# A change to a kernel

A Trainium2 kernel in Tile. Each change is traced through the code before it is run; then its result is given, and at the end why.

## The inputs

From the reference program:

~~~python
kernel_name = 'mk_conv_seq_d2_conv_nchw64_a5f704'
~~~

The reference program's inputs, by name, type and shape:

~~~text
x: float32 [8, 64, 64, 64]
L0_conv_wq: float32 [64, 64]
L0_conv_bq: float32 [64]
L0_conv_wk: float32 [64, 64]
L0_conv_bk: float32 [64]
L0_conv_wv: float32 [64, 64]
L0_conv_bv: float32 [64]
L1_conv_move1: float32 [1, 64, 1, 1]
L1_conv_w1: float32 [64, 64, 1, 1]
L1_conv_cb1: float32 [64]
L1_conv_gamma1: float32 [64]
L1_conv_beta1: float32 [64]
L1_conv_rm1: float32 [64]
L1_conv_rv1: float32 [64]
L1_conv_move3: float32 [1, 64, 1, 1]
L1_conv_w3: float32 [64, 64, 3, 3]
L1_conv_cb3: float32 [64]
L1_conv_gamma3: float32 [64]
L1_conv_beta3: float32 [64]
L1_conv_rm3: float32 [64]
L1_conv_rv3: float32 [64]
L1_conv_move5: float32 [1, 64, 1, 1]
L1_conv_w5: float32 [64, 64, 5, 5]
L1_conv_cb5: float32 [64]
L1_conv_gamma5: float32 [64]
L1_conv_beta5: float32 [64]
L1_conv_rm5: float32 [64]
L1_conv_rv5: float32 [64]
L1_conv_gw: float32 [64, 16]
L1_conv_gb: float32 [64]
~~~

## The kernel

This version passes the check below. Parts that the changes do not touch are left out, as marked.

~~~python
from contextlib import ExitStack
import concourse.bass as bass
import concourse.tile as tile
from concourse import mybir
from concourse._compat import with_exitstack
from concourse.masks import make_identity
F32 = mybir.dt.float32
BF16 = mybir.dt.bfloat16
I32 = mybir.dt.int32
AF = mybir.ActivationFunctionType
ALU = mybir.AluOpType
AX = mybir.AxisListType
PSUM = bass.MemoryType.PSUM
P = 128
C = 64
HH = 64
N = HH * HH
KS = (1, 3, 5)
QB = 512
NQ = N // QB
NK = N // P
ROWS = QB // HH
SPLIT = [slice(0, 224), slice(224, QB)]
H = C
BN_EPS = 1e-5
TAPS = [[(r, c) for r in range(k) for c in range(k)] for k in KS]
FIRST = [0, 1, 10, 35]
DRAM_TILES = (5, 11, 17, 23)
LOW, HIGH = 1e-20, 1e20
@with_exitstack
def conv_seq_kernel(ctx, tc, x, wq, wk, wv, vecs, w1, w3, w5, wtap, gw, out):
# ... lines 32 to 34 left out
    of = out.rearrange("b c h w -> (b c) (h w)")
    img = [slice(0, C), slice(C, P)]
    cp = ctx.enter_context(tc.tile_pool(name="const", bufs=1))
    xp = ctx.enter_context(tc.tile_pool(name="xp", bufs=2))
    bp = ctx.enter_context(tc.tile_pool(name="blocks", bufs=10))
    ep = ctx.enter_context(tc.tile_pool(name="ep", bufs=5))
    fp = ctx.enter_context(tc.tile_pool(name="fp", bufs=1))
    sm = ctx.enter_context(tc.tile_pool(name="small", bufs=2))
    dp = ctx.enter_context(tc.tile_pool(name="dram", bufs=2, space=bass.MemoryType.DRAM))
    ps_s = ctx.enter_context(tc.tile_pool(name="ps_s", bufs=2, space=PSUM))
    ps_a = ctx.enter_context(tc.tile_pool(name="ps_a", bufs=1, space=PSUM))
    ps_m = ctx.enter_context(tc.tile_pool(name="ps_m", bufs=2, space=PSUM))
    def m_tile(name):
        return ps_m.tile([P, QB], F32, tag="m", name=name)
    def x_tile(name):
        return xp.tile([P, N], F32, tag="x", name=f"x_{name}")
    def load_x(name, rows, queues=(nc.sync,)):
        xt = x_tile(name)
        for c in range(4):
            cols = bass.ts(c, N // 4)
            queues[c % len(queues)].dma_start(out=xt[:, cols], in_=xf[rows, cols])
        return xt
    wq_s = cp.tile([P, P], F32, tag="wq", name="wq_s")
    wk_s = cp.tile([P, P], F32, tag="wk", name="wk_s")
    wv_s = cp.tile([P, P], F32, tag="wv", name="wv_s")
    gw_s = cp.tile([P, P], F32, tag="gw", name="gw_s")
    vec = cp.tile([P, 21], F32, tag="vec", name="vec")
    w_all = xp.tile([P, 35 * C], F32, tag="x", name="w_all")
    w_tap = xp.tile([P, FIRST[3], C], F32, tag="v", name="w_tap")
    nc.scalar.dma_start(out=wq_s, in_=wq)
    nc.sync.dma_start(out=wk_s, in_=wk)
    nc.gpsimd.dma_start(out=vec, in_=vecs)
    xt = load_x("0", slice(0, P), (nc.sync, nc.scalar, nc.sync, nc.sync))
    nc.scalar.dma_start(out=wv_s, in_=wv)
    taps = [slice(0, C), slice(C, 10 * C), slice(10 * C, 35 * C)]
    def load_weights():
        nc.vector.memset(w_all[:, 0:1], 0.0)
        for n in (0, 1, 2):
            for h in range(2):
                nc.sync.dma_start(
                    out=w_all[img[h], taps[n]], in_=(w1, w3, w5)[n].rearrange("o i a b -> o (i a b)")
                )
        for h in range(2):
            nc.sync.dma_start(out=w_tap[img[h]], in_=wtap)
        nc.sync.dma_start(out=gw_s, in_=gw)
    move, cb, gamma = vec[:, 0:3], vec[:, 3:6], vec[:, 6:9]
    beta, rm, rv = vec[:, 9:12], vec[:, 12:15], vec[:, 15:18]
    bq_s, bv_s, gb_s = vec[:, 18:19], vec[:, 19:20], vec[:, 20:21]
    ones = cp.tile([P, P], F32, tag="ones", name="ones")
    nc.vector.memset(ones, 1.0)
    ident = cp.tile([P, P], F32, tag="ident", name="ident")
    make_identity(nc, ident)
    wu = cp.tile([P, P], F32, tag="wu", name="wu")
    nc.gpsimd.memset(wu, 0.0)
    rec = cp.tile([P, 8], F32, tag="rec", name="rec")
    fit = cp.tile([P, 2, n_pairs * (NQ + 1)], F32, tag="fit", name="fit")
    lim = cp.tile([P, 3], F32, tag="lim", name="lim")
    nc.vector.memset(lim[:, 0:1], -LOW)
    nc.vector.memset(lim[:, 1:2], HIGH)
    wt = cp.tile([P, FIRST[3], C], BF16, tag="wt", name="wt")
    wc = {
        k: cp.tile([P, k + 3, k * C], BF16, tag=f"wc{k}", name=f"wc{k}") for k in KS[1:]
# ... lines 97 to 99 left out
    sy = [[]] + [
        [
            cp.tile([P, HH + k - 1, HH + k - 1], BF16, tag=f"s{k}", name=f"s{k}")
# ... lines 103 to 110 left out
    mm = cp.tile([P, P], F32, tag="mm", name="mm")
    kb = cp.tile([P, 1], F32, tag="kb", name="kb")
    bv2 = cp.tile([P, 1], F32, tag="bv2", name="bv2")
    ngb = cp.tile([P, 1], F32, tag="ngb", name="ngb")
    inv = cp.tile([P, 3], F32, tag="inv", name="inv")
    def warm(n):
        t = ps_s.tile([P, 2, QB], F32, tag="s", name="warm")[:, 0, :]
        for _ in range(n):
            nc.tensor.matmul(t[:, 0:P], ones, ones, start=True, stop=True)
    def projection():
        t = m_tile("mm_p")
        nc.tensor.matmul(t[:, 0:P], wq_s, wk_s, start=True, stop=True)
        nc.vector.tensor_copy(mm, t[:, 0:P])
    def key_bias():
        t = m_tile("kb_p")
        nc.tensor.matmul(t[:, 0:1], wk_s, bq_s, start=True, stop=True)
        nc.vector.tensor_copy(kb, t[:, 0:1])
    def vectors():
        nc.vector.tensor_scalar(inv, rv, BN_EPS, None, ALU.add)
        nc.vector.tensor_scalar(bv2, bv_s, 2.0, None, ALU.mult)
        nc.vector.tensor_scalar(ngb, gb_s, -1.0, None, ALU.mult)
        nc.scalar.activation(inv, inv, AF.Sqrt)
        nc.scalar.activation(lim[:, 2:3], ones[:, 0:1], AF.Exp)
    sf = cp.tile([P, 3], F32, tag="sf", name="sf")
    nm = cp.tile([P, 3], F32, tag="nm", name="nm")
    def weight_mean(n):
        one = slice(n, n + 1)
        nc.vector.tensor_reduce(nm[:, one], w_all[:, taps[n]], AX.X, ALU.add, negate=True)
        nc.vector.tensor_scalar(nm[:, one], nm[:, one], 1.0 / (C * KS[n] ** 2), None, ALU.mult)
    def weight_scale(n):
        one = slice(n, n + 1)
        nc.vector.tensor_reduce(
            sf[:, one], w_all[:, taps[n]], AX.X, ALU.add, apply_absolute_value=True
        )
        nc.vector.tensor_scalar(sf[:, one], sf[:, one], 1.0 / (C * KS[n] ** 2), None, ALU.mult)
    scale = cp.tile([P, 3], F32, tag="scale", name="scale")
    frac = cp.tile([P, 3], F32, tag="frac", name="frac")
    sh3 = cp.tile([P, 3], F32, tag="sh3", name="sh3")
    shift = cp.tile([P, 1], F32, tag="shift", name="shift")
    def norms():
        nc.vector.reciprocal(inv, inv)
        nc.vector.tensor_tensor(inv, inv, gamma, ALU.mult)
        nc.vector.tensor_tensor(scale, inv, sf, ALU.mult)
        for i, (n, f) in enumerate(((1, 1 / 24), (2, 1 / 360), (2, 1 / 45))):
            nc.vector.tensor_scalar(frac[:, i : i + 1], scale[:, n : n + 1], f, None, ALU.mult)
        nc.vector.tensor_tensor(sh3, cb, rm, ALU.subtract)
        nc.vector.tensor_tensor(sh3, sh3, inv, ALU.mult)
        nc.vector.tensor_tensor(sh3, sh3, beta, ALU.add)
        nc.vector.tensor_reduce(shift, sh3, AX.X, ALU.add)
    diag = cp.tile([C, 3, C], F32, tag="diag", name="diag")
    nmb = cp.tile([P, 3, C], F32, tag="nmb", name="nmb")
    def mean_rows():
        for n in range(3):
            nc.vector.tensor_scalar(diag[:, n, :], ident[0:C, 0:C], nm[0:C, n : n + 1], None, ALU.mult)
    def mean_rows_out():
        pm = m_tile("nmb_p")
        nc.tensor.matmul(
            pm[:, 0 : 3 * C], ones[0:C, :], diag.rearrange("p n c -> p (n c)"), start=True, stop=True
        )
        nc.vector.tensor_copy(nmb, pm[:, 0 : 3 * C].rearrange("p (n c) -> p n c", c=C))
    def centre(n):
        ws = w_tap[:, FIRST[n] : FIRST[n + 1], :]
        nc.vector.tensor_tensor(
            ws, ws, nmb[:, n : n + 1, :].broadcast_to([P, len(TAPS[n]), C]), ALU.add
        )
    def weight_signs(n):
        nc.scalar.activation(
            wt[:, FIRST[n] : FIRST[n + 1], :], w_tap[:, FIRST[n] : FIRST[n + 1], :], AF.Sign
        )
    def tap_row(k, r):
        at = FIRST[k // 2] + k * r
        return wt[:, at : at + k, :].rearrange("p k c -> p (k c)")
    def weight_combinations(k):
        tt, ts, stt = nc.vector.tensor_tensor, nc.vector.tensor_scalar, nc.vector.scalar_tensor_tensor
        w, g = wc[k], [tap_row(k, r) for r in range(k)]
        e, o = (w[:, k + 1 + i, :] for i in range(2))
        def ones_():
            tt(e, g[0], g[2], ALU.add)
            if k == 5:
                tt(e, e, g[4], ALU.add)
                tt(o, g[1], g[3], ALU.add)
            tt(w[:, 0, :], e, o if k == 5 else g[1], ALU.add)
            tt(w[:, 1, :], e, o if k == 5 else g[1], ALU.subtract)
            if k == 5:
                ts(w[:, 0:2, :], w[:, 0:2, :], 5.0, None, ALU.mult)
        def twos(i, g):
            stt(e, g[k - 1], 4.0, g[k - 3], ALU.mult, ALU.add)
            if k == 5:
                stt(e, e, 4.0, g[0], ALU.mult, ALU.add)
                stt(o, g[3], 4.0, g[1], ALU.mult, ALU.add)
            for f in (2.0, -2.0):
                stt(w[:, i, :], o if k == 5 else g[1], f, e, ALU.mult, ALU.add)
                i += 1
        def ends():
            ts(e, g[0], 15.0 if k == 5 else 1.0, None, ALU.mult)
            ts(o, g[k - 1], -15.0 if k == 5 else 4.0, None, ALU.mult)
        steps = [ones_, lambda: twos(2, g)]
        if k == 5:
            steps.append(lambda: twos(4, g[::-1]))
        return steps + [ends]
    class Pair:
        def __init__(self, name, xt):
            self.name, self.x = name, xt
            self.xs = sm.tile([P, 8], F32, tag="xs", name=f"xs_{name}")
            self.q, self.x2, self.s, self.y1, self.acc = {}, {}, {}, {}, {}
            self.es, self.r, self.joint, self.sc, self.gap, self.t = {}, {}, None, None, None, None
        def tile(self, pool, tag, i, shape=(P, QB), dtype=F32):
            return pool.tile(list(shape), dtype, tag=tag, name=f"{tag}_{self.name}_{i}")
        def mean_part(self, c, cols, scalar=False):
            if scalar:
                junk = sm.tile([P, N // 4], BF16, tag="cl", name=f"mean_{self.name}_{c}")
                nc.scalar.activation(
                    junk[:, 0 : cols.stop - cols.start],
                    self.x[:, cols],
                    AF.Identity,
                    accum_out=self.xs[:, c : c + 1],
                )
            else:
                nc.vector.tensor_reduce(self.xs[:, c : c + 1], self.x[:, cols], AX.X, ALU.add)
        def mean_sum(self, parts=4):
            self.xm = self.tile(sm, "xm", 0, (P, 1))
            nc.vector.tensor_reduce(self.xm, self.xs[:, 0:parts], AX.X, ALU.add)
        def mean_scores(self):
            self.pm = m_tile(f"pm_{self.name}")
            for b in range(2):
                nc.tensor.matmul(
                    self.pm[img[b], 0:1], mm[img[b], img[b]], self.xm[img[b]], start=True, stop=True
                )
        def mean_scores_out(self):
            self.mx = self.tile(sm, "mx", 0, (P, 1))
            nc.vector.tensor_scalar(self.mx, self.pm[:, 0:1], 1.0 / N, None, ALU.mult)
            self.nmx = self.tile(sm, "nmx", 0, (P, 1))
            nc.vector.tensor_scalar(self.nmx, self.pm[:, 0:1], -1.0 / N, None, ALU.mult)
        def value_weights(self):
            self.v = self.tile(xp, "v", 0, (P, NK, P))
            wx = self.wx = self.tile(sm, "wx", 0, (P, C + 1))
            for b in range(2):
                nc.vector.tensor_copy(wx[img[b], 0:C], wv_s[img[b], img[b]])
            nc.vector.tensor_tensor(wx[:, C : C + 1], self.mx, kb, ALU.add)
        def values(self, g, unary=True):
            pv = ps_s.tile([P, 2, QB], F32, tag="s", name=f"pv_{self.name}_{g}")
            w = C + 1
            for i in range(4):
                for h in range(2):
                    for b in range(2):
                        nc.tensor.matmul(
                            pv[img[h], b, i * w : (i + 1) * w],
                            self.x[img[b], bass.ds((4 * g + i) * P + h * H, H)],
# ... lines 259 to 267 left out
            if unary:
                if g == 0:
                    self.eu = self.tile(sm, "eu", 0, (P, 2, NK))
# ... lines 271 to 273 left out
        def unary_part(self, g):
            t = self.tile(sm, "cl", g)
# ... lines 276 to 282 left out
            if g == 0:
                self.vu = t
            else:
                if g == 1:
                    old, self.vu = self.vu, self.tile(fp, "vu", 0)
                else:
                    old = self.vu
                nc.vector.tensor_tensor(self.vu, old, t, ALU.add)
        def unary_sum(self):
            for w in (2 * P, P):
                nc.vector.tensor_tensor(
                    self.vu[:, 0:w], self.vu[:, 0:w], self.vu[:, w : 2 * w], ALU.add
                )
            su = self.tile(sm, "su2", 0, (P, 2))
            nc.vector.tensor_reduce(su, self.eu, AX.X, ALU.add)
            self.eub = self.tile(sm, "cl", "s")[:, 0:P]
            for b in range(2):
                nc.vector.tensor_scalar(self.eub[:, img[b]], ones[:, 0:C], su[:, b : b + 1], None, ALU.mult)
        def unary_end(self):
            po = self.po = m_tile(f"po_{self.name}")
            nc.tensor.matmul(po[:, 0:1], self.vu[:, 0:P], ones[:, 0:1], start=True, stop=True)
            nc.tensor.matmul(po[:, 1:2], self.eub, ones[:, 0:1], start=True, stop=True)
        def unary_out(self):
            su = self.tile(sm, "su", 0, (P, 1))
            nc.vector.reciprocal(su, self.po[:, 1:2])
            self.check(su, n_pairs * NQ + int(self.name))
            self.ou = self.tile(sm, "ou", 0, (P, 1))
            nc.vector.scalar_tensor_tensor(self.ou, self.po[:, 0:1], su, bv2, ALU.mult, ALU.add)
        def shifted_unary(self):
            u = self.tile(sm, "u", 0, (P, 1))
            nc.vector.tensor_tensor(u, self.mx, kb, ALU.add)
            for b in range(2):
                nc.vector.tensor_scalar(wu[img[b], img[b]], ones[img[b], 0:C], u[img[b]], None, ALU.mult)
            us = self.tile(sm, "us", 0, (P, NQ))
            ux = self.tile(sm, "ux", 0, (P, NQ))
            um = self.tile(sm, "um", 0, (P, NQ))
            def logits(nb, again):
                pu = m_tile(f"pu_{self.name}_{nb}_{again}")
                nc.tensor.matmul(pu, wu, self.x[:, bass.ts(nb, QB)], start=True, stop=True)
                return pu
            for nb in range(NQ):
                nc.vector.tensor_reduce(um[:, nb : nb + 1], logits(nb, 0), AX.X, ALU.max)
            top = self.tile(sm, "top", 0, (P, 1))
            nc.vector.tensor_reduce(top, um, AX.X, ALU.max, negate=True)
            for nb in range(NQ):
                one = slice(nb, nb + 1)
                eu = self.tile(sm, "cl", f"e{nb}")
# ... lines 330 to 333 left out
            su = self.tile(sm, "su", 1, (P, 1))
            xu = self.tile(sm, "xu", 0, (P, 1))
# ... lines 336 to 338 left out
            nc.vector.tensor_tensor(xu, xu, su, ALU.mult)
            po = m_tile(f"pw_{self.name}")
            nc.tensor.matmul(po[:, 0:1], wv_s, xu, start=True, stop=True)
            self.ou = self.tile(sm, "ou", 0, (P, 1))
            nc.vector.tensor_tensor(self.ou, po[:, 0:1], bv2, ALU.add)
        def check(self, r, i, sides=(0, 1)):
            w = r.shape[-1]
            for side in sides:
                if w < QB:
                    junk = self.tile(sm, "ck", f"{i}_{side}", (P, 8), BF16)
                else:
                    junk = self.tile(fp, "rc", f"ck_{i}_{side}", dtype=BF16)
# ... lines 351 to 357 left out
                )
        def query_tiles(self, qb, two=None):
            self.pq = (two or misc_banks)(f"pq_{self.name}_{qb}")
        def queries(self, qb, b):
            nc.tensor.matmul(
                self.pq[b][img[b], :],
                mm[img[b], img[b]],
                self.x[img[b], bass.ts(qb, QB)],
                start=True,
                stop=True,
            )
        def queries_out(self, qb):
            q = self.q[qb] = self.tile(sm, "q", qb)
            nc.vector.tensor_scalar(q[img[0]], self.pq[0][img[0]], self.mx[img[0]], None, ALU.subtract)
            nc.scalar.activation(q[img[1]], self.pq[1][img[1]], AF.Identity, bias=self.nmx[img[1]])
        def copy_x(self, qb, row):
            self.xc = self.tile(fp, "xc", qb, (P, SPLIT[1].stop - SPLIT[1].start))
            for b in range(2):
                c = SPLIT[1 - b]
                nc.sync.dma_start(
                    out=self.xc[img[1 - b], 0 : c.stop - c.start],
                    in_=xf[row + b * C : row + b * C + C, qb * QB + c.start : qb * QB + c.stop],
                )
        def split_queries(self, qb, b, h):
            c = SPLIT[h]
            w = c.stop - c.start
            data = self.x[img[b], bass.ts(qb, QB)][:, c] if h == b else self.xc[img[h], 0:w]
            nc.tensor.matmul(
                self.pq[h][img[b], 0:w], mm[img[h], img[h]], data, start=True, stop=True
            )
        def split_queries_out(self, qb):
            q = self.q[qb] = self.tile(sm, "q", qb)
            data = [self.pq[h][:, 0 : c.stop - c.start] for h, c in enumerate(SPLIT)]
            nc.vector.tensor_scalar(q[:, SPLIT[0]], data[0], self.mx, None, ALU.subtract)
            nc.scalar.activation(q[:, SPLIT[1]], data[1], AF.Identity, bias=self.nmx)
        def scores(self, qb, j, neg=None):
            ps = ps_s.tile([P, 2, QB], F32, tag="s", name=f"ps_{self.name}_{qb}_{j}")
            for h in range(2):
                for b in range(2):
                    nc.tensor.matmul(
                        ps[img[h], b, :],
                        self.x[img[b], bass.ds(j * P + h * H, H)],
# ... lines 400 to 403 left out
            if neg is not None:
                for b in range(2):
                    nc.tensor.matmul(ps[:, b, :], ones[img[b], :], neg[img[b], :], start=False, stop=True)
            e = ep.tile([P, 2, QB], F32, tag="e", name=f"e_{self.name}_{qb}_{j}")
            nc.scalar.activation(e, ps, AF.Exp, scale=1.0 / 8.0)
            return e
        def weighted(self, qb, j, e):
            if j == 0:
                self.acc[qb] = acc_banks(f"acc_{self.name}_{qb}")
            for b in range(2):
                for h in range(2):
                    nc.tensor.matmul(
                        self.acc[qb][h][img[b], :],
                        self.v[img[h], j, img[b]],
                        e[img[h], b, :],
                        start=(j == 0),
                        stop=(j == NK - 1),
                    )
        def summed(self, qb, j, e, dram=False):
            if dram and j in DRAM_TILES:
                self.add_in_dram(qb, e, j == DRAM_TILES[0])
            elif j == 0:
                self.first = e
            elif j == 1:
                self.es[qb] = self.tile(sm, "es", qb, (P, 2, QB))
                nc.vector.tensor_tensor(self.es[qb], self.first, e, ALU.add)
            else:
                nc.vector.tensor_tensor(self.es[qb], self.es[qb], e, ALU.add)
        def weighted_out(self, qb, parts=(slice(0, QB),)):
            acc = self.acc[qb]
            self.acc[qb] = [self.tile(fp, f"o{h}", qb) for h in range(2)]
            for c in parts:
                nc.scalar.copy(self.acc[qb][0][:, c], acc[0][:, c])
                nc.vector.tensor_copy(self.acc[qb][1][:, c], acc[1][:, c])
        def add_in_dram(self, qb, e, first=False):
            if first:
                self.sent = self.tile(dp, "es", qb, (4, 32, 4, QB // 2))
            out = self.sent.rearrange("g i q c -> (g i) (q c)")
            e = e.rearrange("p b c -> p (b c)")
            if first:
                nc.gpsimd.dma_start(out=out, in_=e)
            else:
                nc.gpsimd.dma_start(out=out, in_=e, accum_op=ALU.add)
        def send(self, qb):
            self.add_in_dram(qb, self.es.pop(qb))
        def gather(self, qb):
            self.parts = self.tile(ep, "e", f"parts_{qb}", (P, 4, QB // 2))
            for q in range(4):
                nc.sync.dma_start(
                    out=self.parts[32 * q : 32 * q + 32, :, :],
                    in_=self.sent[:, :, q, :].rearrange("g i c -> i g c"),
                )
        def fold_first(self, qb):
            two = [self.parts[:, 2 * i : 2 * i + 2, :] for i in range(2)]
            nc.vector.tensor_tensor(two[0], two[0], two[1], ALU.add)
            self.rc = self.tile(fp, "rc", qb, (P, QB // 2))
        def fold(self, qb):
            parts, f, t = self.parts, self.rc, self.parts[:, 0, :]
            nc.vector.tensor_tensor(f, parts[:, 0, :], parts[:, 1, :], ALU.add)
            nc.vector.transpose(out=t, in_=f)
        def fold_last(self, qb):
            t = self.parts[:, 0, :]
            nc.vector.tensor_reduce(
                rec, t.rearrange("p (k i) -> p k i", i=32), AX.X, ALU.add
            )
            nc.vector.reciprocal(rec, rec)
            nc.vector.transpose(out=self.rc, in_=rec.unsqueeze(2).broadcast_to([P, 8, 32]))
        def spread(self, qb):
            rows = self.tile(dp, "rc", qb, (4, QB // 2))
            nc.sync.dma_start(out=rows, in_=self.rc[0:P:32, :])
            self.r[qb] = self.tile(fp, "r", qb)
            for b in range(2):
                nc.sync.dma_start(
                    out=self.r[qb][img[b], :],
                    in_=rows[2 * b : 2 * b + 2, :].rearrange("s c -> (s c)").unsqueeze(0).broadcast_to([C, QB]),
                )
        def sums_wide(self, qb):
            self.sums_p = m_tile(f"su_{self.name}_{qb}")
            es = self.es.pop(qb)
            for b in range(2):
                nc.tensor.matmul(self.sums_p[img[b], :], ones[:, 0:C], es[:, b, :], start=True, stop=True)
        def reciprocals_wide(self, qb, cols):
            if cols.start == 0:
                self.r[qb] = self.tile(fp, "r", qb)
            for a in range(cols.start, cols.stop, P):
                c = slice(a, min(a + P, cols.stop))
                nc.vector.reciprocal(self.r[qb][:, c], self.sums_p[:, c])
        def added(self, qb, cols=slice(0, QB)):
            if cols.start == 0:
                self.x2[qb] = self.tile(bp, "x2", qb)
            acc = self.acc[qb]
            nc.vector.tensor_tensor(self.x2[qb][:, cols], acc[0][:, cols], acc[1][:, cols], ALU.add)
        def finish(self, qb, cols=slice(0, QB)):
            x2 = self.x2[qb][:, cols]
            nc.vector.tensor_tensor(x2, x2, self.r[qb][:, cols], ALU.mult)
            nc.vector.scalar_tensor_tensor(
                x2, x2, self.ou, self.x[:, bass.ts(qb, QB)][:, cols], ALU.add, ALU.add
            )
        def check_block(self, qb, side):
            self.check(rec, int(self.name) * NQ + qb, (side,))
        def join_blocks(self):
            y = [self.tile(sm, "cl", f"j{p}", (P, 2 * QB), BF16) for p in (P, C)]
            self.joint = y, self.tile(sm, "es", "j", (P, 2 * QB))
            for i in range(2):
                cols = bass.ts(i, QB)
                self.y1[NQ - 2 + i] = [t[:, cols] for t in y]
                self.s[NQ - 2 + i] = self.joint[1][:, cols]
        def signs(self, qb, r0=0, r1=ROWS, copy=nc.sync.dma_start):
            if qb not in self.y1:
                self.y1[qb] = [
                    sm.tile([p, QB], BF16, tag=f"y{p}", bufs=4, name=f"y{p}_{self.name}_{qb}")
                    for p in (P, C)
                ]
            y, cols = self.y1[qb], slice(r0 * HH, r1 * HH)
            nc.scalar.activation(y[0][:, cols], self.x2[qb][:, cols], AF.Sign, bias=move[:, 0:1])
            copy(out=y[1][img[0], cols], in_=y[0][img[1], cols])
        def signs_wide(self, qb, n, r0=0, r1=ROWS, copies=(nc.sync.dma_start,) * 2):
            pad, w = pads[n], HH + KS[n] - 1
            rows = slice(qb * ROWS + r0 + pad, qb * ROWS + r1 + pad)
            nc.scalar.activation(
                sy[n][0][:, rows, pad : pad + HH],
                self.x2[qb][:, r0 * HH : r1 * HH].rearrange("p (h w) -> p h w", w=HH),
                AF.Sign,
                bias=move[:, n : n + 1],
            )
            if copies is not None:
                self.copy_signs(qb, n, r0, r1, copies)
        def copy_tile(self):
            self.sc = self.tile(xp, "v", "sc", (P, W5, W5), BF16)
            self.sc3 = self.tile(xp, "x", "sc3", (C, W3, W3), BF16)
            for t, w, pad in ((self.sc, W5, 2), (self.sc3, W3, 1)):
                for r in (0, w - pad):
                    nc.vector.memset(t[:, r : r + pad, :], 0.0)
        def copy_signs(self, qb, n, r0, r1, copies):
            rows = slice(qb * ROWS + r0 + pads[n], qb * ROWS + r1 + pads[n])
            for b in range(2):
                if self.sc is not None and n == 2:
                    copies[b](out=self.sc[img[1 - b], rows, :], in_=sy[n][0][img[b], rows, :])
                elif self.sc is not None and b == 1:
                    copies[b](out=self.sc3[:, rows, :], in_=sy[n][0][img[b], rows, :])
        def combine(self, k, y, d, f, t):
            tt, stt = nc.vector.tensor_tensor, nc.vector.scalar_tensor_tensor
            w = HH + k - 1
            def pairs(rows, r):
                at = min(r, 2)
                fours = rows[:, r - at : r - at + 8, :].rearrange("p (q f) w -> p q (f w)", f=4)
                return fours[:, :, at * w : (at + 2) * w]
            def one(i, r):
                return f[:, i, :, r * w : r * w + w]
            def ends(f):
                return t[:, 2 * k + 2 : 2 * k + 6, :].rearrange("p (q f) w -> p q (f w)", f=2)
            def plus_minus(i, a, by, b):
                for r in range(2):
                    out, op = t[:, i + 2 * r : i + 2 * r + 2, :], (ALU.add, ALU.subtract)[r]
                    if by is None:
                        tt(out, a, b, op)
                    else:
                        stt(out, a, by, b, ALU.mult, op)
            if k == 5:
                d, d4 = d
                def differences():
                    tt(d, y[:, 0:10, :], y[:, 2:12, :], ALU.subtract)
                    nc.vector.tensor_scalar(d4, d, 4.0, None, ALU.mult)
                def first():
                    tt(f[:, 0], pairs(d, 1), pairs(d4, 3), ALU.subtract)
                    tt(f[:, 1], pairs(d4, 1), pairs(d, 3), ALU.subtract)
                    tt(f[:, 2], pairs(d4, 1), pairs(d4, 3), ALU.subtract)
                def second():
                    stt(f[:, 2], pairs(y, 3), -9.0, f[:, 2], ALU.mult, ALU.add)
                    tt(f[:, 3], pairs(d4, 0), pairs(d4, 4), ALU.add)
                def third():
                    stt(ends(f), pairs(d, 2), -17.0, f[:, 3], ALU.mult, ALU.add)
                    plus_minus(0, one(2, 1), None, one(2, 0))
                def fourth():
                    for r in range(2):
                        stt(
                            t[:, 4 + 2 * r : 6 + 2 * r, :], one(0, 0), 2.0 - 4.0 * r, one(0, 1), ALU.mult, ALU.add
                        )
                    plus_minus(8, one(1, 1), 2.0, one(1, 0))
                return differences, first, second, third, fourth
            def differences():
                tt(d[:, 0:8, :], y[:, 0:8, :], y[:, 2:10, :], ALU.subtract)
                stt(f[:, 0], pairs(y, 1), -4.0, pairs(y, 3), ALU.mult, ALU.add)
                plus_minus(0, one(0, 1), None, one(0, 0))
            def last():
                a = pairs(d, 1)
                for r in range(2):
                    stt(
                        t[:, 4 + 2 * r : 6 + 2 * r, :], a[:, :, 0:w], 4.0 * r - 2.0, a[:, :, w:], ALU.mult, ALU.subtract
                    )
                stt(ends(f), pairs(d, 0), 4.0, pairs(d, 2), ALU.mult, ALU.subtract)
            return differences, last
        def rows5(self, qb):
            y = sy[2][0][:, qb * ROWS : qb * ROWS + 12, :]
            d = [self.tile(fp, f"o{i}", f"d{qb}", (P, 10, W5), BF16) for i in range(2)]
            f = self.tile(fp, "r", f"f{qb}", (P, 4, 2, 2 * W5), BF16)
            self.t5 = self.tile(fp, "t5", qb, (P, 16, W5), BF16)
            self.steps5 = self.combine(5, y, d, f, self.t5)
        def rows3(self, qb):
            y = sy[1][0][:, qb * ROWS : qb * ROWS + 10, :]
            rows = self.tile(fp, "o0", f"d3_{qb}", (P, 14, W3), BF16)
            f = rows[:, 10:14, :].rearrange("p (q f) w -> p q (f w)", q=2).unsqueeze(1)
            d, self.t3 = rows[:, 0:10, :], self.tile(fp, "t3", qb, (P, 12, W3), BF16)
            self.steps3 = self.combine(3, y, d, f, self.t3)
        def row_step(self, qb, k, i):
            if i == 0:
                (self.rows5 if k == 5 else self.rows3)(qb)
            (self.steps5 if k == 5 else self.steps3)[i]()
        def row_copies(self, k):
            if k == 5:
                ec = self.tile(fp, "ec", 0, (P, 4 * W5 + 12 * W3), BF16)
                self.c0 = ec[img[0], 0 : 4 * W5].rearrange("p (r w) -> p r w", w=W5)
                self.c3 = ec[img[0], 4 * W5 :].rearrange("p (r w) -> p r w", w=W3)
                self.c1 = ec[img[1], 0 : 12 * W5].rearrange("p (r w) -> p r w", w=W5)
                nc.sync.dma_start(out=self.c0, in_=self.t5[img[1], 8:12, :])
                for rows in (slice(0, 8), slice(12, 16)):
                    to = slice(0, 8) if rows.start == 0 else slice(8, 12)
                    nc.sync.dma_start(out=self.c1[:, to, :], in_=self.t5[img[0], rows, :])
            else:
                nc.sync.dma_start(out=self.c3, in_=self.t3[img[1]])
# ... lines 624 to 641 left out
        def sum_tile(self, qb):
            return bp.tile([P, QB], F32, tag="sb", bufs=9, name=f"sb_{self.name}_{qb}")
        def gap_column(self):
            if self.gap is None:
                self.gap, self.n_gaps = self.tile(sm, "gap", 0, (P, 2 * NQ)), 0
            self.n_gaps += 1
            return self.gap[:, self.n_gaps - 1 : self.n_gaps]
        def begin_rows(self, qb):
            self.s[qb] = self.sum_tile(qb)
            nc.scalar.activation(self.s[qb], self.z1, AF.Identity, bias=shift, scale=scale[:, 0:1])
        def hold(self, z, i, n, by):
            if self.t is None:
                tile_ = self.tile(fp, "pt", 0, (P, 14, 2 * HH))
                self.t = tile_[:, 0:8, :]
                self.pairs = tile_[:, 8:14, :].rearrange("p (k q) (i w) -> p k q i w", q=2, i=2)
            out = self.t[:, i : i + n, :].rearrange("p n w -> p (n w)")
            nc.scalar.activation(out, z, AF.Identity, scale=frac[:, by : by + 1])
        def join(self, z, i, n):
            out = self.t[:, i : i + n, :].rearrange("p n w -> p (n w)")
            nc.vector.scalar_tensor_tensor(out, z, frac[:, 1:2], out, ALU.mult, ALU.add)
        def sums_of_pairs(self):
            t = self.t.rearrange("p (k s) (q w) -> p k s q w", s=2, w=HH)
            for r, op in enumerate((ALU.add, ALU.subtract)):
                nc.vector.tensor_tensor(
                    self.pairs[:, :, :, r, :], t[:, 0:3, 0], t[:, 0:3, 1], op
                )
        def odd_powers(self):
            for n, by in ((1, 2.0), (2, 0.5)):
                d = self.pairs[:, n, :, 1, :]
                nc.scalar.activation(d, d, AF.Identity, scale=by)
        def end_products(self, qb):
            sv = self.s[qb].rearrange("p (q r) -> p q r", q=2)
            for n, at in ((6, 0), (7, 3 * HH)):
                out = sv[:, :, at : at + HH]
                nc.vector.scalar_tensor_tensor(
                    out, self.t[:, n, :].rearrange("p (q w) -> p q w", w=HH), 6.0, out, ALU.mult, ALU.add
                )
            self.t = None
        def add_pair(self, qb, n):
            sv = self.s[qb].rearrange("p (q i r) -> p q i r", q=2, i=2)
            x = self.pairs[:, n].rearrange("p q i w -> p q (i w)")
            for i, by in enumerate(((-4.0, -4.0), (1.0, 4.0), (1.0, 0.25))[n]):
                gap = dict(accum_out=self.gap_column()) if n == 2 else {}
                out = sv[:, :, i, :]
                nc.vector.scalar_tensor_tensor(out, x, by, out, ALU.mult, ALU.add, **gap)
        def rows(self, qb):
            return qb * ROWS, ROWS, self.y1[qb]
        def joint_rows(self, r0, r1):
            y = [t[:, r0 * HH : r1 * HH] for t in self.joint[0]]
            return N // HH - 2 * ROWS + r0, r1 - r0, y
        def conv_tap(self, rows, z, b, h, n, i, first, last):
            r0, nr, y = rows
            if n == 0:
# ... lines 695 to 725 left out
        def gate_mean(self):
            self.ga = self.tile(sm, "ga", 0, (P, 1))
            nc.vector.tensor_reduce(self.ga, self.gap[:, 0 : self.n_gaps], AX.X, ALU.add)
        def gate(self):
            pg = m_tile(f"pg_{self.name}")
            for b in range(2):
                nc.tensor.matmul(
                    pg[img[b], 0:1], gw_s[img[b], img[b]], self.ga[img[b]], start=True, stop=True
                )
            self.gt = self.tile(sm, "gt", 0, (P, 1))
            nc.scalar.activation(self.gt, pg[:, 0:1], AF.Exp, bias=ngb, scale=-1.0 / N)
            nc.vector.tensor_scalar(self.gt, self.gt, 1.0, None, ALU.add)
            nc.vector.reciprocal(self.gt, self.gt)
        def store(self, qb, rows, queue=nc.sync):
            s = self.s.pop(qb)
            nc.vector.scalar_tensor_tensor(s, s, self.gt, self.x2.pop(qb), ALU.mult, ALU.add)
            queue.dma_start(out=of[rows, bass.ts(qb, QB)], in_=s)
    def mix(q, c, one=None, two=None):
        seqs = {}
        for b in range(2):
            own, copy = [], []
            if q is not None:
                own += ["q", None, None, None]
            if c is not None:
                t1, t3, t5 = [[(n, i) for i in range(KS[n] ** 2)] for n in range(3)]
                half0, half1 = (own, copy) if b == 0 else (copy, own)
                n0 = (35 + len(own)) // 2 - 10 - len(half0)
                early = max(7 - len(half0), 0) if q is not None else 0
                early = min(early, n0)
                half0 += t5[0:early] + t3[0:3] + t1 + t3[3:] + t5[early:n0]
                half1 += t5[n0:]
            seqs[b, b], seqs[b, 1 - b] = own, copy
        if c is not None:
            p, rows = c
            z, name = {}, f"{p.name}_{rows[0]}"
        if q is not None:
            q[0].query_tiles(q[1])
        last = {}
        for key, seq in seqs.items():
            for at, t in enumerate(seq):
                if t not in ("q", None):
                    last[key, t[0]] = at
        begun = set()
        for at in range(max(len(seq) for seq in seqs.values())):
            for (b, h), seq in sorted(seqs.items(), key=lambda item: (item[0][0] != item[0][1], item[0])):
                t = seq[at] if at < len(seq) else None
                if t is None:
                    continue
                if t == "q":
                    q[0].queries(q[1], b)
                    continue
                n, i = t
                if n not in z:
                    z[n] = (one_bank, one, two)[n](f"z{n}_{name}")[0 : max(n, 1)]
                p.conv_tap(rows, z, b, h, n, i, (b, h, n) not in begun, at == last[(b, h), n])
                begun.add((b, h, n))
            if q is not None and at == 3:
                q[0].queries_out(q[1])
            for n in range(2):
                if c is not None and at == max(last[(b, 0), n] for b in range(2)):
                    p.convs_out(rows, z, n)
        if c is not None:
            p.convs_out(rows, z, 2)
    def mix_rows(q, c):
# ... lines 790 to 796 left out
            def products(k, *names):
                return [((k, n), i, 0.25) for n in names for i in range(k)]
            seqs[0] += products(5, 4, 5) + products(3, 4, 5, 0, 1, 2, 3) + [((1,), 0, 1.0)]
            seqs[1] += products(5, 0, 1, 2, 3, 6, 7)
        order = []
        for h, seq in enumerate(seqs):
            at = 0.0
            for t in seq:
# ... lines 805 to 807 left out
        if q is not None:
            q[0].query_tiles(q[1])
        left, acc, banks5, ends = {}, None, None, None
        for o in order:
            left[o[3][0]] = left.get(o[3][0], 0) + 1
        for _, h, b, (n, i, _) in order:
            if n == ("q",):
                q[0].split_queries(q[1], b, h)
            elif n == (1,):
                if left[n] == 2:
                    p.z1 = m_tile(f"z{p.name}_{qb}_1")
                p.conv_tap((r0, ROWS, y), [[p.z1]], b, 0, 0, 0, True, True)
            else:
                if banks5 is None:
                    banks5 = score_banks(f"z{p.name}_{qb}_5")
                if n[0] == 3:
                    if acc is None:
# ... lines 825 to 830 left out
                else:
                    if ends is None:
                        ends = m_tile(f"z{p.name}_{qb}_5e")
                    z = ends[:, bass.ts(n[1] - 6, 2 * HH)]
                p.row_product(z, b, *n, i)
# ... lines 836 to 849 left out
    def one_bank(name):
        return [m_tile(name)]
    def banks(pool, tag):
        def two(name):
            t = pool.tile([P, 2, QB], F32, tag=tag, name=name)
            return [t[:, 0, :], t[:, 1, :]]
        return two
    quarters = [slice(c * N // 4, (c + 1) * N // 4) for c in range(4)]
    score_banks = banks(ps_s, "s")
    def acc_banks(name):
        return [ps_a.tile([P, QB], F32, tag=f"acc{h}", name=f"{name}_{h}") for h in range(2)]
    def misc_banks(name):
        return [m_tile(f"{name}_{h}") for h in range(2)]
    def rows_of(pr):
        return slice(pr * P, (pr + 1) * P)
    def attend(pairs):
        pending = None
        n_blocks = n_pairs * NQ
        def block(g):
            return pairs[g // NQ], g % NQ
        def rows(g):
            return pairs[g // NQ], pairs[g // NQ].rows(g % NQ)
        def plan(g):
            at = {}
            def put(i, f, *a):
                at.setdefault(i, []).append((f, a))
            pr, qb = divmod(g, NQ)
            def nx():
                return pairs[pr + 1]
            if g >= 1:
                p, b = block(g - 1)
                put(0, p.weighted_out, b)
                put(0, p.send, b)
                put(0, p.gather, b)
            def both():
                q = block(g + 1) if g + 1 < n_blocks else None
                if g == 0:
                    mix(q, None)
                else:
                    mix_rows(q, rows(g - 3) if g >= 3 else None)
            put(0, both)
            if qb == 4 and pr + 1 < n_pairs:
                put(1, lambda: nx().mean_scores())
                put(1, lambda: nx().mean_scores_out())
                put(2, lambda: nx().value_weights())
            if qb == 0 and pr >= 1 or g == 1:
                put(1, pairs[g // NQ].unary_end)
                put(1, pairs[g // NQ].unary_out)
            if g == 2:
                put(0, mean_rows_out)
            if g >= 3:
                p3, b3 = block(g - 3)
                put(1, p3.begin_rows, b3)
                put(2, p3.sums_of_pairs)
                put(3, p3.odd_powers)
# ... lines 905 to 930 left out
            if g == n_blocks - 4:
                put(14, p.copy_tile)
            if qb == 2 and pr >= 1:
                put(11, pairs[pr - 1].gate_mean)
                put(13, pairs[pr - 1].gate)
            if qb in (2, 3) and pr >= 1:
                for i in range(NQ // 2):
                    put((15, 12)[qb - 2] + 4 * i, pairs[pr - 1].store, NQ // 2 * (qb - 2) + i, rows_of(pr - 1))
            if g == 0:
                for i in range(NQ):
                    put(max(4 * i - 1, 0), pairs[0].values, i)
                    put(4 * i + 1, pairs[0].unary_part, i)
                put(31, pairs[0].unary_sum)
                for i, n in enumerate((2, 1, 0)):
                    put(8 + 8 * i, weight_mean, n)
                    put(12 + 8 * i, weight_scale, n)
            if g == 1:
                put(10, norms)
                put(11, mean_rows)
            if g == 2:
                for i, n in enumerate((2, 1, 0)):
                    put(3 + 3 * i, centre, n)
                    put(4 + 3 * i, weight_signs, n)
                for i, f in enumerate(weight_combinations(5) + weight_combinations(3)):
                    put((9, 11, 14, 16, 26, 28, 29)[i], f)
            if pr + 1 < n_pairs:
                if qb == 2:
                    def begin():
                        pairs[pr + 1] = Pair(str(pr + 1), x_tile(str(pr + 1)))
                    def load(cols):
                        nc.sync.dma_start(out=nx().x[:, cols], in_=xf[rows_of(pr + 1), cols])
                    put(1, begin)
                    for c in range(8):
# ... lines 964 to 976 left out
            if g == n_blocks - 1:
                put(1, pairs[-1].join_blocks)
                put(22, lambda: mix(None, rows(n_blocks - 3), one_bank, score_banks))
                put(27, lambda: mix(None, (pairs[-1], pairs[-1].joint_rows(0, 6)), one_bank, score_banks))
            return at
        for g in range(n_blocks):
            pr, qb = divmod(g, NQ)
            at = plan(g)
            p = pairs[pr]
            for j in range(NK):
                new = (p, qb, j, p.scores(qb, j))
# ... lines 988 to 1001 left out
        for i in range(2):
            nc.tensor.matmul(pre[i], ident, p.x2[i], start=True, stop=False)
        warm(10)
        halves = [slice(r0 * HH, r1 * HH) for r0, r1 in parts]
        p.added(b, halves[0])
# ... lines 1007 to 1010 left out
        for (r0, r1), cols in zip(parts, halves):
# ... lines 1012 to 1017 left out
            p.signs(b, r0, r1, nc.gpsimd.tensor_copy)
        mix(None, (p, p.joint_rows(6, 11)), one_bank, score_banks)
        mix(None, (p, p.joint_rows(11, 16)), one_bank, score_banks)
        p.check(p.r[b], n_blocks - 1)
        p.gate_mean()
        p.gate()
        diag_g = sm.tile([P, P], F32, tag="diag_g", bufs=1, name="diag_g")
        nc.vector.tensor_scalar(diag_g, ident, p.gt, None, ALU.mult)
        rows_p = rows_of(n_pairs - 1)
        for i in range(2):
            nc.tensor.matmul(pre[i], diag_g, p.s[i], start=False, stop=True)
            nc.scalar.copy(p.s[i], pre[i])
            nc.scalar.dma_start(out=of[rows_p, bass.ts(i, QB)], in_=p.s[i])
        for i in range(2, NQ):
            p.store(i, rows_p)
    with tc.manual_schedule():
        first = Pair("0", xt)
        warm(6)
        projection()
        warm(4)
        first.mean_part(0, quarters[0])
        vectors()
        first.mean_part(1, quarters[1], True)
        first.mean_part(2, quarters[2])
        for c in range(2):
            first.mean_part(3 + c, slice(N * (6 + c) // 8, N * (7 + c) // 8), c == 1)
        first.query_tiles(0, score_banks)
        for b in range(2):
            first.queries(0, b)
        load_weights()
        warm(18)
        first.mean_sum(5)
        first.mean_scores()
        first.mean_scores_out()
        first.queries_out(0)
        key_bias()
        first.value_weights()
        attend([first] + [None] * (n_pairs - 1))
    nb_ = sm.tile([P, 1], F32, tag="nb", name="nb")
    nc.vector.tensor_reduce(nb_, fit, AX.XY, ALU.add)
    nc.vector.tensor_scalar(nb_, nb_, n_pairs * (16.0 * NQ + 2.0) - 16.0 + 2 * QB, None, ALU.is_equal)
    pb = m_tile("pb")
    nc.tensor.matmul(pb[:, 0:1], ones, nb_, start=True, stop=True)
    good = sm.tile([P, 1], I32, tag="good", name="good")
    nc.vector.tensor_copy(good, pb[:, 0:1])
    n_good = nc.values_load(good[0:1, 0:1])
    with tc.If(n_good < P):
        neg = fp.tile([P, QB], F32, tag="t5", name="neg")
        nc.vector.memset(neg, 0.0)
        with tc.For_i(0, n_pairs * P, P) as row:
# ... lines 1068 to 1078 left out
            for qb in range(NQ):
                mix((p, qb), None)
                for h in range(QB // P):
                    part = sm.tile([P, 2, NQ], F32, tag="part", name=f"part_{qb}_{h}")
                    for kb_ in range(NQ):
                        ps = ps_s.tile([P, 2, QB], F32, tag="s", name=f"px_{qb}_{h}_{kb_}")
                        for b in range(2):
                            nc.tensor.matmul(
                                ps[:, b, :],
                                p.q[qb][img[b], bass.ts(h, P)],
# ... lines 1089 to 1093 left out
                    nm = sm.tile([P, 2], F32, tag="nmx", name=f"nmx_{qb}_{h}")
                    nc.vector.tensor_reduce(nm, part, AX.X, ALU.max, negate=True)
                    pn = m_tile(f"pn_{qb}_{h}")
                    for b in range(2):
                        nc.tensor.matmul(
                            pn[C * b : C * b + 1, 0:P], nm[:, b : b + 1], ident, start=True, stop=True
                        )
# ... lines 1101 to 1116 left out
            for qb in range(NQ):
                p.signs(qb)
                mix(None, (p, p.rows(qb)), acc_banks, score_banks)
            p.gate_mean()
            p.gate()
            for qb in range(NQ):
                p.store(qb, rows)
def kernel(**inputs):
# ... lines 1125 to 1127 left out
    def twice(w):
        a, b = w.shape
        z = np.zeros((2 * a, 2 * b), w.dtype)
        z[:a, :b] = w
        z[a:, b:] = w
        return z
    def conv(name):
        return np.asarray(inputs["L1_conv_" + name])
    lin = {n: np.asarray(inputs["L0_conv_" + n]) for n in ("wq", "wk", "wv", "bq", "bv")}
    groups = 4
    cg = C // groups
    order = np.arange(C).reshape(cg, groups).T.reshape(C)
    gw, gb = conv("gw"), conv("gb")
    gate_w = np.zeros((C, C), gw.dtype)
    for new, old in enumerate(order):
        g = old // cg
        gate_w[g * cg : (g + 1) * cg, new] = gw[old]
# ... lines 1145 to 1150 left out
    arrays = {
        "x": np.asarray(inputs["x"]),
        "wq": twice(lin["wq"]),
        "wk": twice(lin["wk"]),
        "wv": twice(lin["wv"].T),
        "vecs": np.concatenate([vecs, vecs], axis=0),
        "w1": conv("w1"),
# ... lines 1158 to 1164 left out
    args = [
        nc.dram_tensor(n, a.shape, mybir.dt.from_np(a.dtype), kind="ExternalInput").ap()
        for n, a in arrays.items()
    ]
    res = nc.dram_tensor("out", arrays["in_x"].shape, F32, kind="ExternalOutput").ap()
# ... lines 1170 to 1174 left out
~~~

## The check

Each version is built for the chip and then run in the instruction-level simulator with its race detector on. The run must end, and the outputs must be finite and agree with the reference within bounds. A version can fail by a data race, a semaphore race, a deadlock, NaN or inf, wrong values, a read of memory that it has not written, or a refusal by the build. The simulator fills memory that was never written with NaN and refuses most reads of bytes that still belong to an earlier tile. Tile gives a tile its slot at its first write; tiles of one tag take their slots in the order in which the code first writes them, while other ready work may be reordered; a deadlock over slots is found when the kernel is built. The race detector takes semaphore waits and drains, with what follows from them, as order. Queue order serves between TensorE's matmuls and transposes, except in the row-tile case below; on another engine it does not order a compute instruction's write after an earlier compute instruction's read, whatever the distance. It also counts as data races, when nothing orders them, two engines on one PSUM bank and 32-partition quadrant, reads included; two matmuls from different row tiles of one tiling mode into one bank and quadrant; and two Pool instructions in which different Q7 cores both read or both write the same 16 partitions, the cores being counted from each operand's start partition. A wait on an engine's compute instruction covers its earlier compute instructions. Most reads of SBUF or PSUM bytes last written under another tensor's name are refused, padding included.

## Change 1, to the kernel above

~~~diff
--- before.py
+++ after.py
@@ -65,7 +65,7 @@
     nc.sync.dma_start(out=wk_s, in_=wk)
     nc.gpsimd.dma_start(out=vec, in_=vecs)
     xt = load_x("0", slice(0, P), (nc.sync, nc.scalar, nc.sync, nc.sync))
-    nc.scalar.dma_start(out=wv_s, in_=wv)
+    nc.sync.dma_start(out=wv_s, in_=wv)
     taps = [slice(0, C), slice(C, 10 * C), slice(10 * C, 35 * C)]
     def load_weights():
         nc.vector.memset(w_all[:, 0:1], 0.0)
@@ -114,7 +114,7 @@
     ngb = cp.tile([P, 1], F32, tag="ngb", name="ngb")
     inv = cp.tile([P, 3], F32, tag="inv", name="inv")
     def warm(n):
-        t = ps_s.tile([P, 2, QB], F32, tag="s", name="warm")[:, 0, :]
+        t = m_tile("warm")
         for _ in range(n):
             nc.tensor.matmul(t[:, 0:P], ones, ones, start=True, stop=True)
     def projection():
@@ -856,6 +856,8 @@
         return two
     quarters = [slice(c * N // 4, (c + 1) * N // 4) for c in range(4)]
     score_banks = banks(ps_s, "s")
+    def score_tiles(name):
+        return [ps_s.tile([P, 2, QB], F32, tag="s", name=f"{name}_{h}")[:, 0, :] for h in range(2)]
     def acc_banks(name):
         return [ps_a.tile([P, QB], F32, tag=f"acc{h}", name=f"{name}_{h}") for h in range(2)]
     def misc_banks(name):
@@ -887,15 +889,15 @@
                     mix(q, None)
                 else:
                     mix_rows(q, rows(g - 3) if g >= 3 else None)
-            put(0, both)
+            put(0 if g else 1, both)
             if qb == 4 and pr + 1 < n_pairs:
                 put(1, lambda: nx().mean_scores())
                 put(1, lambda: nx().mean_scores_out())
                 put(2, lambda: nx().value_weights())
             if qb == 0 and pr >= 1 or g == 1:
-                put(1, pairs[g // NQ].unary_end)
-                put(1, pairs[g // NQ].unary_out)
-            if g == 2:
+                put(1 if pr else 3, pairs[g // NQ].unary_end)
+                put(1 if pr else 3, pairs[g // NQ].unary_out)
+            if g == 1:
                 put(0, mean_rows_out)
             if g >= 3:
                 p3, b3 = block(g - 3)
@@ -944,15 +946,15 @@
                 for i, n in enumerate((2, 1, 0)):
                     put(8 + 8 * i, weight_mean, n)
                     put(12 + 8 * i, weight_scale, n)
+                put(28, mean_rows)
             if g == 1:
-                put(10, norms)
-                put(11, mean_rows)
-            if g == 2:
                 for i, n in enumerate((2, 1, 0)):
                     put(3 + 3 * i, centre, n)
                     put(4 + 3 * i, weight_signs, n)
                 for i, f in enumerate(weight_combinations(5) + weight_combinations(3)):
-                    put((9, 11, 14, 16, 26, 28, 29)[i], f)
+                    put(17 + 2 * i, f)
+            if g == 2:
+                put(10, norms)
             if pr + 1 < n_pairs:
                 if qb == 2:
                     def begin():
@@ -1041,11 +1043,11 @@
         first.mean_part(2, quarters[2])
         for c in range(2):
             first.mean_part(3 + c, slice(N * (6 + c) // 8, N * (7 + c) // 8), c == 1)
-        first.query_tiles(0, score_banks)
+        first.query_tiles(0, score_tiles)
         for b in range(2):
             first.queries(0, b)
         load_weights()
-        warm(18)
+        warm(14)
         first.mean_sum(5)
         first.mean_scores()
         first.mean_scores_out()
~~~

### Trace

1. The diff, hunk by hunk.
- Hunk 1: the load of `wv_s` moves from the ACT queue to the SP queue.
- Hunk 2: `warm` takes its tile from `ps_m`, tag "m" (one bank, 2 slots), instead of tag "s".
- Hunk 3: new `score_tiles` gives two separate tag "s" tiles, bank 0 of each.
- Hunk 4: `both` moves to step 1 for g=0; `unary_end`/`unary_out` of pair 0 move to step 3 of g=1; `mean_rows_out` moves from g=2 to g=1, step 0.
- Hunk 5: `mean_rows` moves to g=0 step 28; `centre`, `weight_signs` and the combinations move to g=1; `norms` moves to g=2 step 10.
- Hunk 6: the first queries use `score_tiles`; `warm(18)` becomes `warm(14)`.

2. Hunk 1. A plain fp32 DRAM to SBUF copy is legal from SP. On the SP queue it now follows three of the four quarter loads of x and precedes the weight loads. Its printed readers are `value_weights` and `shifted_unary`, and Tile makes them wait on this DMA's completion whichever queue issues it.

3. Hunk 2, prologue order of tag "m" with 2 slots:
- warm(6) takes slot A, has no reader and is released after its last matmul.
- `mm_p` takes B and is released after `tensor_copy(mm, ...)`.
- warm(4) takes A.
- warm(14) takes B; it needs the copy into `mm`, written earlier in the code.
- `pm_0` takes A and is released by the two `tensor_scalar` in `mean_scores_out`.
- `kb_p` takes B.

Does any tile need a slot whose release comes later in program order? At most two are live and each release precedes the request, so no cycle forms. `t[:, 0:P]` of a [128, 512] fp32 tile is 128 columns within one bank, and `start=True` overwrites. The warm write into B after VectorE's read of `mm_p` is ordered through the tile release.

4. Hunk 2, the tail `warm(10)`. It follows `nc.tensor.matmul(pre[i], ident, p.x2[i], start=True, stop=False)`, and `pre[0]`, `pre[1]` stay live until after `p.gate()`. If `pre` were two "m" tiles, the warm tile would wait for ever. The allocation of `pre` is in left-out lines 988 to 1001. The printed lines bound it: between the open and close of `pre`, `mix(None, ..., one_bank, score_banks)` allocates z0 and z1 through `m_tile`, and `gate` allocates `pg` the same way. With both "m" slots held by `pre`, those could never be placed, so `pre` does not fill tag "m". A remaining doubt is `sums_p` from `sums_wide`, an "m" tile whose call site is unseen. It holds one slot; the other slot's last user is a conv output of the mixes at steps 22 and 27, evacuated by `convs_out` within `mix`. Two live tiles never share a bank, so the warm matmul's `start=True` clears no written-bits of `pre`.

5. Hunks 3 and 6, tag "s". After hunk 2 nothing of tag "s" precedes the queries. `pq_0_0_0` takes slot 0 and `pq_0_0_1` slot 1, filling the pool. `queries(0, b)` writes `pq[b][img[b], :]`: b=0 partitions 0 to 63 from rows 0 to 63, b=1 partitions 64 to 127 from rows 64 to 127. The two row tiles land in different banks and quadrants. `queries_out` reads exactly those ranges, VectorE on tile 0 and ScalarE on tile 1, so no unwritten byte is read and no bank is shared. The releases need `mx` and `nmx`, which need `pm_0`, an "m" tile; had warm stayed on "s", warm(14) would have deadlocked here, and hunk 2 removes that. The next "s" request is `scores(0, 0)` or `values(0)`, both written after `queries_out(0)`.

6. Hunk 4, `both` at g=0. It is `mix(block(1), None)`: two "m" tiles, freed by `queries_out` at `at == 3`. `q[1]` is first read by `scores(1, 0)`, 31 steps later. Tag "q" has 2 slots, q0 and q1. At step 1, `both` is put before `unary_part(0)` and shares no tile with it.

7. Hunk 4, `mean_rows_out` at g=1 step 0. It is put after `both`, which is `mix_rows(q, None)`. It reads `diag`, written by `mean_rows` at g=0 step 28. `mean_rows` reads `nm[0:C, n]`; `weight_mean` runs at steps 8, 16 and 24 for n = 2, 1, 0, so all three columns exist. It needs one "m" slot after the two query tiles. Where `mix_rows` releases them is left out. If `split_queries_out` came at a later step, it would stand behind the `nmb` copy on VectorE and behind the `Exp` of later scores on ScalarE, both of which need TensorE past the `nmb_p` matmul, and the slot would never free; but the earlier placement at g=2 step 0 followed the same call form, `mix_rows(q, None)` as g < 3, so the release point relative to it is identical. `po_0` at step 3 is freed at once by `unary_out`.

8. `unary_end` at step 3 holds `eub` (tag "cl", 2 slots) and `vu` two steps longer. `ou` is read by `finish` of block 0. Its step is in left-out lines 905 to 930. `finish` also needs `r`, which comes after `send`, `gather`, three folds and `spread`, and `added`; step 3 is early in that chain. A call before step 3 would raise at build on the missing `self.ou`. No printed "cl" allocation falls in steps 1 to 3 of g=1.

9. Hunk 5, weights. `centre(n)` at g=1 steps 3, 6, 9 reads `nmb`, written at step 0, and `w_tap`, loaded in `load_weights`. `weight_signs(n)` follows at 4, 7, 10. The combinations number 4 for k=5 and 3 for k=3, at steps 17, 19, 21, 23, 25, 27, 29, all below NK = 32 and after the signs. Their order is kept, so the scratch rows `e`, `o` end with the values of `ends`. The first conv is `mix_rows` at g=3. `w_tap` frees its "v" slot earlier, which only eases the pool.

10. `norms` at g=2 step 10 reads `inv` from `vectors` and `sf` from g=0 steps 12, 20, 28, and runs once. `scale`, `shift` and `frac` are read by `begin_rows`, `hold` and `join`, tied to `rows(g - 3)` with g >= 3, and by `convs_out` in the tail mixes and in the `mix` under `tc.If`. All come after g=2. It touches neither `w_all` nor `w_tap`, so pair 1's x load at g=2 is not held up.

11. Weighing. No added tile grows PSUM or SBUF: tags and shapes are the existing ones, 4 + 2 + 2 banks. Every moved reader still follows its writer. The riskiest new access is `warm(10)` asking for an "m" slot while `pre` is open; the later `one_bank` mixes and `pg = m_tile(...)` show that slot is obtainable. Second is the later `ou`, against an unseen step of `finish`. The forecast is a pass, with a slot deadlock in the tail as the likeliest alternative.

Verdict before the run: it passes the check (chance of passing: 80 in 100).

### Result

The version passed the check. It also gave the right result on a Trainium2 chip.

## Why change 1 passed

A near version deadlocked:

~~~text
DeadlockException: Deadlock detected!
Tile warm_20410 (needed by I-20411, InstMatmult from kernel.py::119) is waiting for a slot of tag 'acc0' of pool 'ps_a' (bufs=1); all of that tag's slots are held by pre_0_20406.
If the tiles on a line above must be live at the same time, raise bufs= for their tag or give some of them another tag.
  line 1180, in kernel: with tile.TileContext(nc) as tc:
~~~

From that version to this one:

~~~diff
--- before.py
+++ after.py
@@ -115,5 +115,5 @@
     inv = cp.tile([P, 3], F32, tag="inv", name="inv")
     def warm(n):
-        t = ps_a.tile([P, QB], F32, tag="acc0", name="warm")
+        t = m_tile("warm")
         for _ in range(n):
             nc.tensor.matmul(t[:, 0:P], ones, ones, start=True, stop=True)
@@ -301,14 +301,6 @@
         def unary_end(self):
             po = self.po = m_tile(f"po_{self.name}")
-            for i, data in enumerate((self.vu, self.eub)):
-                for h in range(2):
-                    for b in range(2):
-                        nc.tensor.matmul(
-                            po[img[b], i : i + 1],
-                            data[img[h], img[b]],
-                            ones[img[h], 0:1],
-                            start=(h == 0),
-                            stop=(h == 1),
-                        )
+            nc.tensor.matmul(po[:, 0:1], self.vu[:, 0:P], ones[:, 0:1], start=True, stop=True)
+            nc.tensor.matmul(po[:, 1:2], self.eub, ones[:, 0:1], start=True, stop=True)
         def unary_out(self):
             su = self.tile(sm, "su", 0, (P, 1))
~~~

The weak point is the PSUM tag that `warm` borrows, because one function serves the prologue and the tail. The rule comes from the message and the code: a tile waits for a free slot of its tag, so if every holder of the tag's slots needs for its release TensorE work written after the waiting matmul, a cycle closes, since `tc.manual_schedule()` keeps TensorE's instructions in written order.

In the tail, `warm(10)` stands between `nc.tensor.matmul(pre[i], ident, p.x2[i], start=True, stop=False)` and `nc.tensor.matmul(pre[i], diag_g, p.s[i], start=False, stop=True)`. The near version had `t = ps_a.tile([P, QB], F32, tag="acc0", name="warm")`. The message shows `pre_0_20406` holding the single "acc0" slot while `warm_20410` waits for it. `pre_0` is released only after the closing matmul and `nc.scalar.copy(p.s[i], pre[i])`, both written after the warm matmuls. Tile found this while building, so no program reached a chip.

`t = m_tile("warm")` avoids this: "m" has 2 slots, and `pre_0` sits in `ps_a`. Tag "s" would likely deadlock too (not run): `score_tiles` holds both slots across `warm(14)`, until `queries_out(0)`, which needs `mean_scores`. In the prologue each "m" tile is released by code written before the request two tiles later. The chip run gave the right result.

The trace in hindsight. Step 4 decided it, showing from the `one_bank` mixes and `pg` that `pre` cannot fill tag "m"; step 5 explained why "s" had to be left. The message places `pre_0` in "acc0".

Several steps rested on left-out lines or a guess: step 3's slot letters, step 4 on `sums_p` and the other slot's last user, step 7 on the release inside `mix_rows` (closed by likeness to the earlier placement), step 8 on the step of `finish`, step 10 on the readers in `convs_out`. The result settles the tail slot, the `nmb_p` slot and the later `ou`. Step 5's deadlock on "s" is not run.

To carry over. When a helper such as a warm-up matmul moves to another PSUM tag, list at each of its call sites which tiles hold that tag's slots, and check that one holder is released by code written before the call.
